# A change to a kernel

A Trainium2 kernel in Tile. Each change is traced through the code before it is run; then its result is given, and at the end why.

## The kernel

This version passes the check below. Parts that the changes do not touch are left out, as marked.

~~~python
from contextlib import ExitStack, contextmanager
import numpy as np
import concourse.bass as bass
import concourse.tile as tile
from concourse import mybir
from concourse._compat import with_exitstack
F32 = mybir.dt.float32
F16 = mybir.dt.float16
BF16 = mybir.dt.bfloat16
I32 = mybir.dt.int32
AF = mybir.ActivationFunctionType
ALU = mybir.AluOpType
AX = mybir.AxisListType
P = 128
D = 128
LN_EPS = 1e-5
BN_EPS = 1e-5
G = 8
W = 152
AHEAD = 3
BEHIND = 1
CB = 4
KG = 65
UE = 256
UT = UE // P
UG = P * G // UE
WC = 256
WOVER = 32
QB = 7
class Plan:
    def __init__(self, n_nodes: int, n_edges: int):
        self.n_nodes, self.n_edges = n_nodes, n_edges
        self.windows, u = [], 0
        while u < UG * KG:
            n = 1
            while u + n < UG * KG and self.reach(u * UE, (u + n + 1) * UE) <= WC:
                n += 1
            self.windows.append((u, n))
            u += n
    def reach(self, a: int, b: int) -> float:
        nodes = self.n_nodes * ((b / self.n_edges) ** 2 - (a / self.n_edges) ** 2)
        return nodes * (1 + 4 / (b - a) ** 0.5) + 2
    def below(self, e: int) -> int:
        q = e / self.n_edges
        return int(self.n_nodes * (q * q - 8 * q * (q * (1 - q) / self.n_edges) ** 0.5)) - 1
    def above(self, e: int) -> int:
        q = e / self.n_edges
        return int(self.n_nodes * (q * q + 8 * q * (q * (1 - q) / self.n_edges) ** 0.5)) + 2
    def unit(self, u: int) -> int:
        return min(WOVER, int(2 * np.ceil(self.reach(u * UE, (u + 1) * UE) / 2)))
    def group(self, s: int) -> int:
        b = min((s + 1) * P * G, self.n_edges)
        return min(W, int(8 * np.ceil(self.reach(s * P * G, b) / 8)))
def runs(widths):
    first = 0
    for i in range(1, len(widths) + 1):
        if i == len(widths) or widths[i] != widths[first]:
            yield first, i - first, widths[first]
            first = i
@with_exitstack
def gnn_kernel(ctx: ExitStack, tc: tile.TileContext, t: dict, out: bass.AP):
    nc = tc.nc
    x, src, dst, edge_attr = t["x"], t["src"], t["dst"], t["edge_attr_128"]
    N, E = x.shape[0], src.shape[0]
    NB = -(-N // P)
    NF = N // P
    assert N % P and E % G == 0
    GE = P * G
    NGF = E // GE
    RP = (E - NGF * GE) // G
    assert RP > 0
    NG = NGF + 1
    assert NG <= P and KG < NGF
    NCH = -(-NB // CB)
    NX = N // P
    LX = max(q for q in range(1, 7) if NX % q == 0)
    NW = -(-N // W)
    NU, NUA = KG * UG, NG * UG
    NT = KG * G
    NQ = -(-NB // QB)
    assert NB == NQ * QB
    plan = Plan(N, E)
    windows = plan.windows
    window_of = {u: c for c, (a, n) in enumerate(windows) for u in range(a, a + n)}
    pairs = [min(2, len(windows) - c) for c in range(0, len(windows), 2)]
    CODES = NB * max(plan.unit(u) for u in range(NU))
    MID = CODES // 2
    const = ctx.enter_context(tc.tile_pool(name="const", bufs=1))
    big = ctx.enter_context(tc.tile_pool(name="big", bufs=1))
    dram = ctx.enter_context(tc.tile_pool(name="dram", bufs=1, space=bass.MemoryType.DRAM))
    ps_e = ctx.enter_context(tc.tile_pool(name="ps_e", bufs=2, space=bass.MemoryType.PSUM))
    ps_c = ctx.enter_context(tc.tile_pool(name="ps_c", bufs=1, space=bass.MemoryType.PSUM))
    psum = ctx.enter_context(ExitStack())
    ps_a = psum.enter_context(tc.tile_pool(name="ps_a", bufs=3, space=bass.MemoryType.PSUM))
    ps_n = psum.enter_context(tc.tile_pool(name="ps_n", bufs=1, space=bass.MemoryType.PSUM))
    small = ctx.enter_context(tc.tile_pool(name="small", bufs=3))
    work = ctx.enter_context(tc.tile_pool(name="work", bufs=3))
    edge = ctx.enter_context(tc.tile_pool(name="edge", bufs=3))
    acc = big.tile([P, N + WC], F32)
    srcs = big.tile([P, NG * G], I32)
    dloc = big.tile([P, NG, G], F32)
    slo = big.tile([P, NT], F32)
    code = big.tile([P, NT], F32)
    brow = const.tile([1, NG], I32)
    hrow = const.tile([1, len(windows)], I32)
    urow = const.tile([1, NU], I32)
    wrow = const.tile([1, NG], I32)
    total = const.tile([1, 1], I32)
    tables = [dram.tile([N, D], F32, name=f"table{i}") for i in range(4)]
    resid = dram.tile([N, D], F32, name="resid")
    counts = [dram.tile([P, NQ, n, QB, WC], F16, name=f"counts{c}") for c, n in enumerate(pairs)]
    def chunks():
        for c in range(NCH):
            b0 = c * CB
            n0 = b0 * P
            yield c, b0, n0, min(CB * P, N - n0)
    def rows_io(eng, view, tl, b0, w, store):
        n0, nb = b0 * P, w // P
        pairs = []
        if nb:
            pairs.append((view[n0 : n0 + nb * P].rearrange("(b p) d -> p b d", p=P), tl[:, :nb, :]))
        if w % P:
            pairs.append((view[n0 + nb * P : n0 + w], tl[: w % P, nb, :]))
        for d, s in pairs:
            eng.dma_start(d, s) if store else eng.dma_start(s, d)
    def load_nodes(view, b0, w):
        xs = work.tile([P, CB, D], F32, name="xs", bufs=4)
        if w % P:
            nc.vector.memset(xs[:, w // P, :], 0.0)
        rows_io(nc.sync, view, xs, b0, w, False)
        return xs
    def by_group(pool, v, name):
        a = pool.tile([NG, GE], I32, name=name)
        m = NGF // 32 * 32
        nc.vector.memset(a[m:], -1)
        nc.sync.dma_start(a[:m], v[: m * GE].rearrange("(g e) -> g e", e=GE))
        nc.sync.dma_start(a[m:NGF], v[m * GE : NGF * GE].rearrange("(g e) -> g e", e=GE))
        nc.sync.dma_start(a[NGF:, : E - NGF * GE], v[NGF * GE :].rearrange("(o e) -> o e", o=1))
        return a
    depth = [0]
    @contextmanager
    def in_order(*more_engines):
        with ExitStack() as stack:
            if not depth[0]:
                stack.enter_context(tc.manual_schedule(engines={
                    mybir.EngineType.DVE, mybir.EngineType.PE, mybir.EngineType.Activation,
                    *more_engines}))
            depth[0] += 1
            yield
            depth[0] -= 1
# ... lines 151 to 153 left out
    pre = first.enter_context(tc.tile_pool(name="prep", bufs=1))
    def first_rows(v):
        return (v[: P * NX].rearrange("(p b) d -> p b d", p=P),
                v[P * NX :].rearrange("(p b) d -> p b d", b=1))
    x_rows, x_over = first_rows(x)
    table_rows, table_over = first_rows(tables[0])
    x_first = pre.tile([P, NX, D], F32)
    x_last = pre.tile([N - P * NX, 1, D], F32)
# ... lines 162 to 168 left out
    chunk_ends = [n0 + w for _, _, n0, w in chunks()]
    def reached(end, places, edges):
        return next((at for at in places if plan.below(at * edges) >= end), None)
    gine_ends = {e: reached(e, range(1, NG), GE) for e in chunk_ends}
# ... lines 173 to 175 left out
    diff = const.tile([P, P], I32)
    nc.gpsimd.iota(diff, pattern=[[1, P]], base=0, channel_multiplier=-1)
    ident = const.tile([P, P], F32)
    nc.vector.tensor_scalar(ident, diff, 0.0, None, op0=ALU.is_equal)
    ident16 = const.tile([P, P], F16)
    nc.vector.tensor_copy(ident16, ident)
    ident_b = const.tile([P, P], BF16)
    nc.vector.tensor_copy(ident_b, ident)
    iota = const.tile([P, W], F32)
    nc.gpsimd.iota(iota, pattern=[[1, W]], base=0, channel_multiplier=0,
                   allow_small_or_imprecise_dtypes=True)
    numbers = ps_c.tile([P, 2 * 512], F32)
    cols = numbers[:, 2 * 512 - W :]
    nc.vector.tensor_copy(cols, iota)
    more = const.tile([P, NW], F32)
    nc.gpsimd.iota(more, pattern=[[W, NW]], base=W, channel_multiplier=0,
                   allow_small_or_imprecise_dtypes=True)
    ones = const.tile([1, P], F32)
    nc.vector.memset(ones, 1.0)
    eps_ln = const.tile([P, 1], F32)
    nc.vector.memset(eps_ln, LN_EPS)
    eps_bn = const.tile([P, 1], F32)
    nc.vector.memset(eps_bn, BN_EPS)
    nc.vector.memset(acc[:, N:], 0.0)
    def bank_a():
        return ps_a.tile([P, 512], F32, name="pa")
    def bank_e():
        return ps_e.tile([P, 512], F32, name="pe")
    def bank_n():
        return ps_n.tile([P, 512], F32, name="pn")
    def norm(xs, store):
        n, nb = xs.shape[0], xs.shape[1]
        st = small.tile([P, 6, 6], F32, name="st")
        mv = small.tile([P, 6, 2], F32, name="mv")
        for j in range(nb):
            nc.vector.bn_stats(st[:n, j, :], xs[:, j, :])
        for j in range(nb):
            nc.vector.bn_aggr(mv[:n, j, :], st[:n, j, :])
        rs = small.tile([P, 2, 6], F32, name="rs")
        nc.scalar.activation(rs[:n, 0, :nb], mv[:n, :nb, 1], AF.Sqrt, bias=eps_ln[:n], scale=1.0)
        def finish():
            nc.vector.reciprocal(rs[:n, 0, :nb], rs[:n, 0, :nb])
            nc.vector.scalar_tensor_tensor(rs[:n, 1, :nb], mv[:n, :nb, 0], -1.0, rs[:n, 0, :nb],
                                           op0=ALU.mult, op1=ALU.mult)
            for j in range(nb):
                bias, scale = rs[:n, 1, j : j + 1], rs[:n, 0, j : j + 1]
                if j < (nb + 1) // 2:
                    nc.scalar.activation(xs[:, j, :], xs[:, j, :], AF.Relu, bias=bias, scale=scale)
                else:
                    nc.gpsimd.tensor_scalar(xs[:, j, :], xs[:, j, :], scale, bias, op0=ALU.mult,
                                            op1=ALU.add)
            if nb > 1:
                late = xs[:, (nb + 1) // 2 :]
                nc.gpsimd.tensor_scalar_max(late, late, 0.0)
            store()
        return finish
    def product(bank, w_t, rhs, w):
        p = bank()
        nc.tensor.matmul(p[:, :w], w_t, rhs, start=True, stop=True)
        return p[:, :w]
    def rows_of(bank, z, w):
        pt = bank().rearrange("p (b d) -> p b d", d=D)
        for j in range(-(-w // P)):
            n = min(P, w - j * P)
            nc.tensor.transpose(pt[:n, j, :], z[:, j * P : j * P + n], ident)
        return pt
    def parts_of(w):
        if w // P:
            yield P, slice(0, w // P)
        if w % P:
            yield w % P, slice(w // P, w // P + 1)
    def staged(*stages, over=None):
        with in_order():
            steps = Steps(stages)
            for chunk in list(chunks()) if over is None else over:
                steps.begin(chunk)
                steps.step()
            steps.end()
    class Steps:
        def __init__(self, stages):
            self.stages, self.under_way = stages, []
        def begin(self, chunk):
            self.under_way.append([chunk, 0, None])
        def step(self):
            for at in reversed(self.under_way):
                at[2] = self.stages[at[1]](*at[0], at[2])
                at[1] += 1
            self.under_way = [at for at in self.under_way if at[1] < len(self.stages)]
        def end(self):
            while self.under_way:
                self.step()
    cols16 = numbers[:, : 2 * 512 - W].bitcast(F16)
    assert CODES <= cols16.shape[-1]
    row = const.tile([P, 1], F32)
    nc.gpsimd.iota(row, pattern=[[0, 1]], base=-MID, channel_multiplier=1,
                   allow_small_or_imprecise_dtypes=True)
    for b in range(0, CODES, P):
        n = min(P, CODES + CODES % 2 - b)
        blk = small.tile([P, P], F16, name="blk")
        nc.vector.tensor_scalar(blk, ident, 0.0, float(b), op0=ALU.mult, op1=ALU.add)
        nc.vector.tensor_scalar(blk, blk, row, None, op0=ALU.add)
        nc.tensor.transpose(cols16[:, b : b + n], blk[:n], ident16[:n, :n])
    def transposed(f, j, step, n):
        p_t = bank_a()
        v = f[:n, j : j + (P - 1) * step + 1 : step]
        nc.tensor.transpose(p_t[:, :n], v, ident[:n, :n])
        return p_t[:, :n]
    sg = pre.tile([NG, GE], F32)
    nc.vector.tensor_copy(sg, si)
    for j in range(G):
        nc.vector.tensor_scalar_max(srcs_g[:, :, j], transposed(sg, j, G, NG), 0.0)
    def norm_first(b, got):
        if b < NX:
            xs, to = x_first[:, b : b + LX], table_rows[:, b : b + LX]
        else:
            xs, to = x_last[:], table_over
        return norm(xs, lambda: nc.sync.dma_start(to, xs))
    staged(norm_first, lambda b, finish: finish(), over=[(b,) for b in range(0, NX + 1, LX)])
    with tc.tile_pool(name="prep2", bufs=1) as pre2:
        dg = pre.tile([NG, GE], F32)
        nc.vector.tensor_copy(dg, di)
        high = pre2.tile([NG, GE], F32)
        nc.vector.tensor_scalar(high, dg, 0.0, 1.0e6, op0=ALU.is_lt, op1=ALU.mult)
        nc.vector.tensor_add(high, high, dg)
        ends = pre2.tile([NG, 3 + 2 * UG], F32)
# ... lines 301 to 305 left out
        steps = pre2.tile([NG, GE - 1], F32)
        nc.vector.tensor_tensor(steps, high[:, 1:], high[:, : GE - 1], ALU.subtract)
        nc.vector.tensor_reduce(ends[:, 2:3], steps, AX.X, ALU.min)
        span = pre2.tile([NG, 1], F32)
        nc.vector.tensor_tensor(span, ends[:, 1:2], ends[:, 0:1], ALU.subtract)
        reach = pre2.tile([NG, NW], F32)
        extra = pre2.tile([NG, 1], F32)
        nc.vector.tensor_scalar(reach, more[:NG, :], span, None, op0=ALU.is_le, op1=ALU.add,
                                accum_out=extra)
        def in_rows(cols, name):
            p_r = bank_e()
            for i, col in enumerate(cols):
                nc.tensor.matmul(p_r[:1, i * NG : (i + 1) * NG], col, ident[:NG, :NG],
                                 start=True, stop=True)
            r = pre2.tile([1, len(cols), NG], F32, name=name)
            nc.vector.tensor_copy(r.rearrange("o c g -> o (c g)"), p_r[:1, : len(cols) * NG])
            return r
# ... lines 323 to 325 left out
        lo_u = pre2.tile([1, NUA], F32)
        nc.vector.tensor_copy(lo_u.rearrange("o (g h) -> o g h", h=UG), lo_r.rearrange("o h g -> o g h"))
        hi_u = pre2.tile([1, NUA], F32)
# ... lines 329 to 332 left out
        room = pre2.tile([1, NUA], F32)
        diff_r = pre2.tile([1, NUA], F32)
        bad = pre2.tile([1, 7], F32)
        def worst(i, n):
            nc.vector.tensor_reduce(bad[:, i : i + 1], diff_r[:, :n], AX.X, ALU.max)
# ... lines 338 to 347 left out
        first_u = pre2.tile([1, NU], F32)
# ... lines 349 to 364 left out
        for i, (u, end) in enumerate(early):
# ... lines 366 to 370 left out
        some = pre2.tile([1, 1], F32)
        nc.vector.tensor_reduce(some, bad, AX.X, ALU.max)
        nc.vector.tensor_scalar(total, some, 0.0, None, op0=ALU.is_ge)
        nc.vector.tensor_tensor(diff_r[:, :NU], lo_u[:, :NU], first_u, ALU.subtract)
        nc.vector.tensor_scalar(urow, diff_r[:, :NU], float(WC - 1), 0.0, op0=ALU.min, op1=ALU.max)
        def spread(r, n):
            p_b = bank_e()
            nc.tensor.matmul(p_b[:, :n], ones, r, start=True, stop=True)
            return p_b[:, :n]
        base_all = pre2.tile([P, NG], F32)
# ... lines 381 to 383 left out
        def by_tile(f, name):
            v = pre2.tile([P, KG, G], F32, name=name)
            for j in range(G):
                nc.vector.tensor_copy(v[:, :, j], transposed(f, j * P, 1, KG))
            return v
        s_t = by_tile(sg, "s_t").rearrange("p g j -> p (g j)")
        d_t = by_tile(dg, "d_t")
        block_i = pre2.tile([P, NT], I32)
        nc.vector.tensor_copy(block_i, s_t)
        nc.vector.tensor_scalar(block_i, block_i, 7, None, op0=ALU.arith_shift_right)
        block = pre2.tile([P, NT], F32)
# ... lines 395 to 407 left out
    vrows = const.tile([12, D], F32)
    at, r = {}, 0
# ... lines 410 to 413 left out
        at[name] = r
# ... lines 415 to 417 left out
    vcols = const.tile([P, 12], F32)
    nc.vector.tensor_copy(vcols, p_v[:, :12])
    def vec(name, layer=0):
        return vcols[:, at[name] + layer : at[name] + layer + 1]
    w0 = {}
    for name in ("L0_gnn_W1", "L0_gnn_W2"):
        w0[name] = const.tile([D, 2, D], F32, name=name)
        nc.sync.dma_start(w0[name], t[name].rearrange("l i o -> i l o"))
    w1 = {}
    for name in ("w1a", "w1b", "w2a", "w2b"):
        raw = small.tile([D, D], F32, name="wraw")
# ... lines 429 to 431 left out
        w1[name] = const.tile([D, D], F32, name=name)
        nc.vector.tensor_copy(w1[name], p_w[:, :D])
    own = {}
    for name in ("eps1", "eps2"):
        e = t["L1_gnn_" + name]
        own[name] = const.tile([P, 1], F32, name=name)
        nc.sync.dma_start(own[name], bass.AP(tensor=e.tensor, offset=e.offset, ap=[[0, P], [1, 1]]))
        nc.vector.tensor_scalar_add(own[name], own[name], 1.0)
    setup.close()
    full = edge_attr[: NGF * GE].rearrange("(g p j) d -> g p (j d)", p=P, j=G)
    rest = edge_attr[NGF * GE :].rearrange("(p j) d -> p (j d)", j=G)
    def load_rows(pool, g, n):
        rows = pool.tile([P, G, D], F32, name="rows", bufs=AHEAD + 2)
        to = rows.rearrange("p g d -> p (g d)")
        if n < P:
            nc.sync.dma_start(to[:n], rest)
        elif isinstance(g, int):
            nc.sync.dma_start(to, full[g])
        else:
            nc.sync.dma_start(to, full[bass.ds(g, 1)].rearrange("o p f -> (o p) f"))
        return rows
    def gather(table, n, idx):
        g = edge.tile([P, G, D], F32, name="g", bufs=8)
        for j in range(G):
            nc.gpsimd.indirect_dma_start(
                out=g[:n, j, :], out_offset=None, in_=table,
                in_offset=bass.IndirectOffsetOnAxis(ap=idx[:n, j : j + 1], axis=0))
        return g
    def places(dl, w):
        onehot = edge.tile([P, G, W], F32, name="onehot")[:, :, :w]
        nc.vector.tensor_tensor(onehot, cols[:, None, :w].to_broadcast([P, G, w]),
                                dl[:, :, None].to_broadcast([P, G, w]), ALU.is_equal)
        return onehot
    def sums(g, n, onehot, rows):
        if rows is not None:
            nc.vector.tensor_add(g[:n], g[:n], rows[:n])
            nc.scalar.activation(g[:n], g[:n], AF.Relu)
        pe = bank_e()[:, : onehot.shape[-1]]
        for j in range(G):
            nc.tensor.matmul(pe, g[:n, j, :], onehot[:n, j, :], start=j == 0, stop=j == G - 1)
        return pe
    class Places:
        def __init__(self, row, most):
            self.row, self.most, self.got = row, most, {}
        def ready(self, s):
            if s not in self.got:
                e = min(s + 8, self.row.shape[-1])
                _, got = nc.values_load_multi_w_load_instructions(
                    self.row[0:1, s:e], engines=[mybir.EngineType.DVE], min_val=0, max_val=self.most)
                self.got = dict(zip(range(s, e), got))
        def at(self, s, w):
            self.ready(s)
            return bass.ds(self.got[s], w)
    class Columns(Places):
        def __init__(self, bases):
            super().__init__(bases, N)
            self.late = []
        def add(self, s, sums):
            a = acc[:, self.at(s, sums.shape[-1])]
            nc.vector.tensor_add(a, a, sums)
        def later(self, s, sums, behind):
            self.late.append((s, sums))
            while len(self.late) > behind:
                self.add(*self.late.pop(0))
    class Counter:
        def __init__(self, pool, zero):
            self.pool, self.zero = pool, zero
            self.at = Places(urow, WC - 1)
            self.wins, self.late, self.chores = {}, [], []
            for c in range(2):
                self.clear(c)
            while self.chores:
                self.chores.pop(0)()
        def clear(self, c):
            if c < len(windows):
                win = self.wins[c] = self.pool.tile([P, NB, WC + WOVER], F16, name="win", bufs=2)
                flat = win.rearrange("p b w -> p (b w)").bitcast(F32)
                n = flat.shape[-1] // NQ
                for q in range(NQ):
                    self.chores.append(lambda v=flat[:, q * n : (q + 1) * n], n=n: nc.scalar.copy(
                        v, self.zero.to_broadcast([P, n])))
        def store(self, c):
            to = counts[c // 2][:, :, c % 2]
            v = self.wins[c].rearrange("p (q b) w -> p q b w", b=QB)[:, :, :, :WC]
            for q in range(NQ):
                self.chores.append(lambda q=q: nc.sync.dma_start(to[:, q], v[:, q]))
        def flush(self):
            while self.late:
                u, b, n, w, pa = self.late.pop(0)
                v = self.wins[window_of[u]][:, b : b + n, self.at.at(u, w)]
                nc.vector.tensor_add(v, v, pa[:, : n * w].rearrange("p (b w) -> p b w", w=w))
        def count(self, u):
            w = plan.unit(u)
            width = NB * w
            los, ats = [], []
            for j in range(UT):
                col = u * UT + j
                lo_j = self.pool.tile([P, P], F16, name="lo_j", bufs=2 * UT)
                nc.vector.tensor_scalar(lo_j, cols16[:, MID : MID + P], slo[:, col : col + 1], None,
                                        op0=ALU.is_equal)
                at_j = self.pool.tile([P, CODES], F16, name="at_j", bufs=2 * UT)
                nc.vector.tensor_scalar(at_j[:, :width], cols16[:, :width], code[:, col : col + 1],
                                        None, op0=ALU.is_equal)
                los.append(lo_j)
                ats.append(at_j)
            self.at.ready(max(u - 1, 0))
            self.flush()
            most = 512 // w
            per = -(-NB // -(-NB // most))
            for b in range(0, NB, per):
                n = min(per, NB - b)
                pa = bank_a()
                for j in range(UT):
                    nc.tensor.matmul(pa[:, : n * w], los[j], ats[j][:, b * w : (b + n) * w],
                                     start=j == 0, stop=j == UT - 1)
                self.late.append((u, b, n, w, pa))
            c = window_of[u]
            a, n = windows[c]
            if u == a and c:
                self.store(c - 1)
            if u == a + n // 2 and c:
                self.clear(c + 1)
            for _ in range(2 if u + 1 < a + n else len(self.chores)):
                if self.chores:
                    self.chores.pop(0)()
        def end(self):
            self.flush()
            self.store(len(windows) - 1)
            while self.chores:
                self.chores.pop(0)()
    def begin(table):
        for c, b0, n0, w in chunks():
            h = load_nodes(table, b0, w)
            pt = bank_a()
            for j in range(-(-w // P)):
                nc.tensor.transpose(pt[:, j * P : (j + 1) * P], h[:, j, :], ident)
            nc.scalar.copy(acc[:, n0 : n0 + w], pt[:, :w])
    def split(table, xp):
        def high(c, b0, n0, w, got):
            h = load_nodes(table, b0, w)
            b = slice(b0, b0 - (-w // P))
            nc.scalar.copy(xp[0][:, b], h[:, : -(-w // P)])
            return h[:, : -(-w // P)], b
        def middle(c, b0, n0, w, got):
            h, b = got
            nc.vector.tensor_tensor(h, h, xp[0][:, b], ALU.subtract)
            nc.scalar.copy(xp[1][:, b], h)
            return got
        def low(c, b0, n0, w, got):
            h, b = got
            nc.vector.tensor_tensor(xp[2][:, b], h, xp[1][:, b], ALU.subtract)
        staged(high, middle, low)
    def begin_of_parts(c, b0, n0, w, xp, scale):
        pt = bank_e()
        for j in range(-(-w // P)):
            for i in range(3):
                nc.tensor.matmul(pt[:, j * P : (j + 1) * P], xp[i][:, b0 + j, :], ident_b,
                                 start=i == 0, stop=i == 2)
        nc.scalar.activation(acc[:, n0 : n0 + w], pt[:, :w], AF.Copy, scale=scale)
    def gine_edges(pool, l, counter, nodes):
        table = tables[l]
        with in_order():
            if l == 0:
                begin(table)
            rows = {}
            steps, rest = Steps(nodes), list(chunks())
            cs = Columns(brow)
            half = min((a for a, _ in windows), key=lambda a: abs(2 * a - NU))
            first, last = (0, half) if l == 0 else (half, NU)
            u = first
            for s in range(NG):
                n = P if s < NGF else RP
                for r in range(s if s else 0, min(s + AHEAD + 1, NG)):
                    if r not in rows:
                        rows[r] = load_rows(pool, r, P if r < NGF else RP)
                g = gather(table, n, srcs[:, s * G : (s + 1) * G])
                onehot = places(dloc[:, s, :], plan.group(s))
                while u < last and (u - first) * (NG - 2) < (s + 1) * (last - first):
                    counter.count(u)
                    u += 1
                cs.ready(max(s - BEHIND, 0))
                cs.later(s, sums(g, n, onehot, rows.pop(s)), BEHIND)
                rows[s] = None
                steps.step()
                ready = gine_ends[rest[0][2] + rest[0][3]]
                if ready is not None and ready <= s + 1 - BEHIND:
                    steps.begin(rest.pop(0))
            counter.flush()
            while cs.late:
                cs.add(*cs.late.pop(0))
            for chunk in rest:
                steps.begin(chunk)
                steps.step()
            steps.end()
            if l:
                counter.end()
        anew(table, None, pool, nodes)
    def gin_edges(pool, l, nodes):
        table = tables[2 + l]
        xp = [pool.tile([P, NB, D], BF16, name=f"xp{i}") for i in range(3)]
        split(table, xp)
        with in_order():
            steps, rest = Steps(nodes), list(chunks())
            cs, ch = Columns(brow), Columns(hrow)
            pieces = [(c, q) for c in range(len(pairs)) for q in range(NQ)]
            own_terms = list(chunks()) if l == 0 else []
            done = 0
            def begin_nodes(s):
                c = done // NQ
                u = windows[2 * c][0] if c < len(pairs) else NU
                for chunk in list(rest):
                    end = chunk[2] + chunk[3]
                    counted, gathered = counted_ends[end], gine_ends[end]
                    by_counts = counted is not None and u >= counted
                    by_groups = gathered is not None and s >= gathered and (
                        u == NU or chunk[2] >= gathered_from)
# ... lines 648 to 652 left out
            def piece(c, q):
                nonlocal pa
                n = pairs[c]
                piece_t = pool.tile([P, QB * 2 * WC], F16, name="piece", bufs=5)
                flat = piece_t[:, : n * QB * WC]
                nc.sync.dma_start(flat, counts[c][:, q].rearrange("p n b w -> p (n b w)"))
                v = flat.rearrange("p (n b w) -> p n b w", b=QB, w=WC)
                if q == 0:
                    pa = bank_a()[:, : n * WC].rearrange("p (n w) -> p n w", w=WC)
                if q == NQ - 1:
                    ch.ready(2 * c)
                for b in range(QB):
                    for i in range(3):
                        nc.tensor.matmul(pa, xp[i][:, q * QB + b, :], v[:, :, b, :],
                                         start=q + b + i == 0,
                                         stop=q == NQ - 1 and b == QB - 1 and i == 2)
                if q == NQ - 1:
                    for k in range(n):
                        ch.add(2 * c + k, pa[:, k, :])
            def pieces_to(n):
                nonlocal done
                while done < min(n, len(pieces)):
                    piece(*pieces[done])
                    done += 1
                    for _ in range(5):
                        if own_terms:
                            begin_of_parts(*own_terms.pop(0), xp, own[f"eps{l + 1}"])
            for s in range(KG, NG):
                n = P if s < NGF else RP
                g = gather(table, n, srcs[:, s * G : (s + 1) * G])
                onehot = places(dloc[:, s, :], plan.group(s))
                pieces_to(max(3, -(-(s - KG + 1) * len(pieces) // (NG - KG - 1))))
                cs.ready(max(s - BEHIND, KG))
                cs.later(s, sums(g, n, onehot, None), BEHIND)
                steps.step()
                begin_nodes(s + 1 - BEHIND)
            while cs.late:
                cs.add(*cs.late.pop(0))
            for chunk in rest:
                steps.begin(chunk)
                steps.step()
            steps.end()
        anew(table, own[f"eps{l + 1}"], None, nodes)
    def anew(table, scale, pool, nodes):
        def own_term(rows, n, n0):
            h = work.tile([P, CB, D], F32, name="xs", bufs=4)
            nc.sync.dma_start(h[:n, 0, :], rows)
            pt = bank_a()
            nc.tensor.transpose(pt[:, :n], h[:n, 0, :], ident[:n, :n])
            to = acc[:, n0 : n0 + n] if isinstance(n0, int) else acc[:, bass.ds(n0, n)]
            nc.scalar.activation(to, pt[:, :n], AF.Copy, scale=1.0 if scale is None else scale)
        def of_windows(g, n):
            col = g * G
            idx = small.tile([P, G], I32, name="idx")
            dl = small.tile([P, G], F32, name="dl")
            if isinstance(g, int):
                nc.vector.tensor_copy(idx, srcs[:, col : col + G])
                nc.vector.tensor_scalar_add(dl, dloc[:, g, :], float(W))
                at_g = slice(g, g + 1)
            else:
                nc.vector.tensor_copy(idx, srcs[:, bass.ds(col, G)])
                nc.vector.tensor_scalar_add(
                    dl, dloc.rearrange("p g j -> p (g j)")[:, bass.ds(col, G)], float(W))
                at_g = bass.ds(g, 1)
            k = nc.values_load(wrow[0:1, at_g], min_val=1, max_val=NW)
            b = nc.values_load(brow[0:1, at_g], engines=[mybir.EngineType.DVE],
                               min_val=0, max_val=N)
            with tc.For_i(0, k) as i:
                nc.vector.tensor_scalar_add(dl, dl, -float(W))
                g_t = gather(table, n, idx)
                pe = sums(g_t, n, places(dl, W), load_rows(pool, g, n) if pool is not None else None)
                at_c = nc.s_assert_within(b + i * W, min_val=0, max_val=N)
                a = acc[:, bass.ds(at_c, W)]
                nc.vector.tensor_add(a, a, pe)
        with tc.If(nc.values_load(total[0:1, 0:1], min_val=0, max_val=1) > 0):
            with tc.For_i(0, NF) as b:
                own_term(table[bass.ds(b * P, P), :], P, b * P)
            own_term(table[NF * P :, :], N - NF * P, NF * P)
            with tc.For_i(0, NGF) as g:
                of_windows(g, P)
            of_windows(NGF, RP)
            staged(*nodes)
    def batch_norm(l):
        st = small.tile([P, NCH, 6], F32, name="bst")
        def first(c, b0, n0, w, got):
            p = product(bank_n, w0["L0_gnn_W1"][:, l, :], acc[:, n0 : n0 + w], w)
            nc.vector.bn_stats(st[:, c, :], p)
            nc.scalar.copy(acc[:, n0 : n0 + w], p)
        def end():
            mv = small.tile([P, 2], F32, name="bmv")
            nc.vector.bn_aggr(mv, st.rearrange("p c s -> p (c s)"))
            bn = small.tile([P, 5], F32, name="bn")
            nc.scalar.activation(bn[:, 0:1], mv[:, 1:2], AF.Sqrt, bias=eps_bn, scale=1.0)
            nc.vector.reciprocal(bn[:, 1:2], bn[:, 0:1])
            nc.vector.tensor_mul(bn[:, 2:3], bn[:, 1:2], vec("L0_gnn_gamma", l))
            nc.vector.tensor_add(bn[:, 3:4], mv[:, 0:1], vec("L0_gnn_b1", l))
            nc.vector.tensor_tensor(bn[:, 3:4], vec("L0_gnn_b1", l), bn[:, 3:4], ALU.subtract)
            nc.vector.tensor_mul(bn[:, 4:5], bn[:, 3:4], bn[:, 2:3])
            nc.vector.tensor_add(bn[:, 4:5], bn[:, 4:5], vec("L0_gnn_beta", l))
            return bn[:, 2:3], bn[:, 4:5]
        return (first,), end
    def store_rows(table, pt, b0, w):
        h = work.tile([P, CB, D], F32, name="h")
        for n, b in parts_of(w):
            nc.vector.tensor_copy(h[:n, b, :], pt[:n, b, :])
        rows_io(nc.sync, table, h, b0, w, True)
    def add_rows(xs, pt, w):
        for n, b in parts_of(w):
            nc.vector.tensor_add(xs[:n, b, :], xs[:n, b, :], pt[:n, b, :])
    def gine_nodes(l, scale, bias):
        def scaled(c, b0, n0, w, got):
            y = work.tile([P, CB * P], F32, name="y", bufs=2)
            nc.scalar.activation(y[:, :w], acc[:, n0 : n0 + w], AF.Relu, bias=bias, scale=scale)
            return y
        def second(c, b0, n0, w, y):
            p = product(bank_e, w0["L0_gnn_W2"][:, l, :], y[:, :w], w)
            z = acc[:, n0 : n0 + w] if l == 0 else work.tile([P, CB * P], F32, name="z", bufs=2)[:, :w]
            nc.scalar.activation(z, p, AF.Relu, bias=vec("L0_gnn_b2", l))
            return z
        def rows(c, b0, n0, w, z):
            return rows_of(bank_a, z, w)
        def residual(c, b0, n0, w, pt):
            xs = load_nodes(x, b0, w)
            add_rows(xs, pt, w)
            rows_io(nc.sync, resid, xs, b0, w, True)
            return norm(xs[:, : -(-w // P)],
                        lambda: rows_io(nc.sync, tables[2], xs, b0, w, True))
        if l == 0:
            staged(scaled, second, rows,
                   lambda c, b0, n0, w, pt: store_rows(tables[1], pt, b0, w))
        else:
            staged(scaled, second, rows, residual, lambda c, b0, n0, w, finish: finish())
    with tc.tile_pool(name="gine", bufs=1) as gine:
        zero = gine.tile([P, 1], F32)
        nc.vector.memset(zero, 0.0)
        counter = Counter(gine, zero)
        for l in range(2):
            stages, end = batch_norm(l)
            gine_edges(gine, l, counter, stages)
            gine_nodes(l, *end())
    psum.close()
    ps_a = psum.enter_context(tc.tile_pool(name="ps_p", bufs=2, space=bass.MemoryType.PSUM))
    ps_n = psum.enter_context(tc.tile_pool(name="ps_m", bufs=2, space=bass.MemoryType.PSUM))
    def gin_nodes(l):
        k = str(l + 1)
        def hidden(c, b0, n0, w, got):
            p = product(bank_n, w1[f"w{k}a"], acc[:, n0 : n0 + w], w)
            y = work.tile([P, CB * P], F32, name="y", bufs=2)
            nc.scalar.activation(y[:, :w], p, AF.Relu, bias=vec(f"L1_gnn_b{k}a"))
            return y
        def second(c, b0, n0, w, y):
            p = product(bank_n, w1[f"w{k}b"], y[:, :w], w)
            z = work.tile([P, CB * P], F32, name="z", bufs=2)[:, :w]
            nc.scalar.activation(z, p, AF.Identity if l else AF.Relu, bias=vec(f"L1_gnn_b{k}b"))
            if l == 0:
                nc.scalar.activation(acc[:, n0 : n0 + w], z, AF.Copy, scale=own["eps2"])
            return z
        def table_3(c, b0, n0, w, z):
            store_rows(tables[3], rows_of(bank_n, z, w), b0, w)
        def result(c, b0, n0, w, z):
            xs = load_nodes(resid, b0, w)
            add_rows(xs, rows_of(bank_n, z, w), w)
            rows_io(nc.sync, out, xs, b0, w, True)
        return hidden, second, (result if l else table_3)
    with tc.tile_pool(name="gin", bufs=1) as gin:
        for l in range(2):
            gin_edges(gin, l, gin_nodes(l))
_INS = ["x", "src", "dst", "edge_attr_128",
        "L0_gnn_W1", "L0_gnn_b1", "L0_gnn_gamma", "L0_gnn_beta", "L0_gnn_W2", "L0_gnn_b2",
        "L1_gnn_w1a", "L1_gnn_b1a", "L1_gnn_w1b", "L1_gnn_b1b", "L1_gnn_eps1",
        "L1_gnn_w2a", "L1_gnn_b2a", "L1_gnn_w2b", "L1_gnn_b2b", "L1_gnn_eps2"]
def kernel(**inputs):
    import concourse.bacc as bacc
    from concourse.bass_utils import run_bass_kernel_spmd
    nc = bacc.Bacc("TRN2", target_bir_lowering=False, num_devices=1)
    arrays, args = {}, {}
    for name in _INS:
        a = np.asarray(inputs[name])
        a = np.ascontiguousarray(a.reshape(1) if a.ndim == 0 else a)
        arrays[f"in_{name}"] = a
        args[name] = nc.dram_tensor(f"in_{name}", a.shape, mybir.dt.from_np(a.dtype),
                                    kind="ExternalInput").ap()
    out = nc.dram_tensor("out", arrays["in_x"].shape, F32, kind="ExternalOutput").ap()
# ... lines 836 to 840 left out
~~~

## The check

Each version is built for the chip and then run in the instruction-level simulator with its race detector on. The run must end, and the outputs must be finite and agree with the reference within bounds. A version can fail by a data race, a semaphore race, a deadlock, NaN or inf, wrong values, a read of memory that it has not written, or a refusal by the build. The simulator fills memory that was never written with NaN and refuses most reads of bytes that still belong to an earlier tile. Tile gives a tile its slot at its first write; tiles of one tag take their slots in the order in which the code first writes them, while other ready work may be reordered; a deadlock over slots is found when the kernel is built.

## Change 1, to the kernel above

~~~diff
--- before.py
+++ after.py
@@ -20,12 +20,12 @@
 AHEAD = 3
 BEHIND = 1
 CB = 4
-KG = 65
+KG = 70
 UE = 256
 UT = UE // P
 UG = P * G // UE
 WC = 256
-WOVER = 32
+WOVER = 30
 QB = 7
 class Plan:
     def __init__(self, n_nodes: int, n_edges: int):
@@ -95,7 +95,6 @@
     ps_n = psum.enter_context(tc.tile_pool(name="ps_n", bufs=1, space=bass.MemoryType.PSUM))
     small = ctx.enter_context(tc.tile_pool(name="small", bufs=3))
     work = ctx.enter_context(tc.tile_pool(name="work", bufs=3))
-    edge = ctx.enter_context(tc.tile_pool(name="edge", bufs=3))
     acc = big.tile([P, N + WC], F32)
     srcs = big.tile([P, NG * G], I32)
     dloc = big.tile([P, NG, G], F32)
@@ -106,7 +105,8 @@
     urow = const.tile([1, NU], I32)
     wrow = const.tile([1, NG], I32)
     total = const.tile([1, 1], I32)
-    tables = [dram.tile([N, D], F32, name=f"table{i}") for i in range(4)]
+    tables = [dram.tile([N, D], F32, name=f"table{i}") for i in range(3)]
+    tables.append(dram.tile([N, 3 * D], BF16, name="table3"))
     resid = dram.tile([N, D], F32, name="resid")
     counts = [dram.tile([P, NQ, n, QB, WC], F16, name=f"counts{c}") for c, n in enumerate(pairs)]
     def chunks():
@@ -123,8 +123,8 @@
             pairs.append((view[n0 + nb * P : n0 + w], tl[: w % P, nb, :]))
         for d, s in pairs:
             eng.dma_start(d, s) if store else eng.dma_start(s, d)
-    def load_nodes(view, b0, w):
-        xs = work.tile([P, CB, D], F32, name="xs", bufs=4)
+    def load_nodes(pool, view, b0, w):
+        xs = pool.tile([P, CB, D], F32, name="xs", bufs=4 if pool is work else 8)
         if w % P:
             nc.vector.memset(xs[:, w // P, :], 0.0)
         rows_io(nc.sync, view, xs, b0, w, False)
@@ -255,6 +255,8 @@
         def __init__(self, stages):
             self.stages, self.under_way = stages, []
         def begin(self, chunk):
+            if any(not at[1] for at in self.under_way):
+                self.step()
             self.under_way.append([chunk, 0, None])
         def step(self):
             for at in reversed(self.under_way):
@@ -450,15 +452,21 @@
         else:
             nc.sync.dma_start(to, full[bass.ds(g, 1)].rearrange("o p f -> (o p) f"))
         return rows
-    def gather(table, n, idx):
-        g = edge.tile([P, G, D], F32, name="g", bufs=8)
+    def in_parts(table):
+        return table.shape[-1] == 3 * D
+    def gather(pool, table, n, idx):
+        if in_parts(table):
+            g = pool.tile([P, G, 3 * D], BF16, name="g", bufs=5)
+        else:
+            g = pool.tile([P, G, D], F32, name="g", bufs=8 if pool is edge else 6)
         for j in range(G):
             nc.gpsimd.indirect_dma_start(
                 out=g[:n, j, :], out_offset=None, in_=table,
                 in_offset=bass.IndirectOffsetOnAxis(ap=idx[:n, j : j + 1], axis=0))
         return g
-    def places(dl, w):
-        onehot = edge.tile([P, G, W], F32, name="onehot")[:, :, :w]
+    def places(pool, table, dl, w):
+        onehot = pool.tile([P, G, W], BF16 if in_parts(table) else F32, name="onehot",
+                           bufs=3)[:, :, :w]
         nc.vector.tensor_tensor(onehot, cols[:, None, :w].to_broadcast([P, G, w]),
                                 dl[:, :, None].to_broadcast([P, G, w]), ALU.is_equal)
         return onehot
@@ -467,8 +475,10 @@
             nc.vector.tensor_add(g[:n], g[:n], rows[:n])
             nc.scalar.activation(g[:n], g[:n], AF.Relu)
         pe = bank_e()[:, : onehot.shape[-1]]
-        for j in range(G):
-            nc.tensor.matmul(pe, g[:n, j, :], onehot[:n, j, :], start=j == 0, stop=j == G - 1)
+        terms = [(j, f) for j in range(G) for f in range(0, g.shape[-1], D)]
+        for j, f in terms:
+            nc.tensor.matmul(pe, g[:n, j, f : f + D], onehot[:n, j, :], start=(j, f) == terms[0],
+                             stop=(j, f) == terms[-1])
         return pe
     class Places:
         def __init__(self, row, most):
@@ -561,33 +571,39 @@
                 self.chores.pop(0)()
     def begin(table):
         for c, b0, n0, w in chunks():
-            h = load_nodes(table, b0, w)
+            h = load_nodes(work, table, b0, w)
             pt = bank_a()
             for j in range(-(-w // P)):
                 nc.tensor.transpose(pt[:, j * P : (j + 1) * P], h[:, j, :], ident)
             nc.scalar.copy(acc[:, n0 : n0 + w], pt[:, :w])
     def split(table, xp):
+        def part(b, i):
+            return xp[:, b, i * D : (i + 1) * D]
         def high(c, b0, n0, w, got):
-            h = load_nodes(table, b0, w)
+            h = load_nodes(work, table, b0, w)[:, : -(-w // P)]
             b = slice(b0, b0 - (-w // P))
-            nc.scalar.copy(xp[0][:, b], h[:, : -(-w // P)])
-            return h[:, : -(-w // P)], b
+            nc.scalar.copy(part(b, 0), h)
+            return h, b
         def middle(c, b0, n0, w, got):
             h, b = got
-            nc.vector.tensor_tensor(h, h, xp[0][:, b], ALU.subtract)
-            nc.scalar.copy(xp[1][:, b], h)
+            nc.vector.tensor_tensor(h, h, part(b, 0), ALU.subtract)
+            nc.scalar.copy(part(b, 1), h)
             return got
         def low(c, b0, n0, w, got):
             h, b = got
-            nc.vector.tensor_tensor(xp[2][:, b], h, xp[1][:, b], ALU.subtract)
+            nc.vector.tensor_tensor(part(b, 2), h, part(b, 1), ALU.subtract)
         staged(high, middle, low)
-    def begin_of_parts(c, b0, n0, w, xp, scale):
+    def load_parts(table, xp):
+        nc.vector.memset(xp[:, NB - 1], 0.0)
+        for c, b0, n0, w in chunks():
+            rows_io(nc.sync, table, xp[:, b0 : b0 - (-w // P)], b0, w, False)
+    def of_parts(xp, b, nb, scale, to):
         pt = bank_e()
-        for j in range(-(-w // P)):
+        for j in range(nb):
             for i in range(3):
-                nc.tensor.matmul(pt[:, j * P : (j + 1) * P], xp[i][:, b0 + j, :], ident_b,
-                                 start=i == 0, stop=i == 2)
-        nc.scalar.activation(acc[:, n0 : n0 + w], pt[:, :w], AF.Copy, scale=scale)
+                nc.tensor.matmul(pt[:, j * P : (j + 1) * P], xp[:, b + j, i * D : (i + 1) * D],
+                                 ident_b, start=i == 0, stop=i == 2)
+        nc.scalar.activation(to, pt[:, : to.shape[-1]], AF.Copy, scale=scale)
     def gine_edges(pool, l, counter, nodes):
         table = tables[l]
         with in_order():
@@ -604,8 +620,8 @@
                 for r in range(s if s else 0, min(s + AHEAD + 1, NG)):
                     if r not in rows:
                         rows[r] = load_rows(pool, r, P if r < NGF else RP)
-                g = gather(table, n, srcs[:, s * G : (s + 1) * G])
-                onehot = places(dloc[:, s, :], plan.group(s))
+                g = gather(edge, table, n, srcs[:, s * G : (s + 1) * G])
+                onehot = places(edge, table, dloc[:, s, :], plan.group(s))
                 while u < last and (u - first) * (NG - 2) < (s + 1) * (last - first):
                     counter.count(u)
                     u += 1
@@ -625,11 +641,11 @@
             steps.end()
             if l:
                 counter.end()
-        anew(table, None, pool, nodes)
+        anew(edge, table, None, pool, nodes)
     def gin_edges(pool, l, nodes):
         table = tables[2 + l]
-        xp = [pool.tile([P, NB, D], BF16, name=f"xp{i}") for i in range(3)]
-        split(table, xp)
+        xp = pool.tile([P, NB, 3 * D], BF16, name="xp")
+        (load_parts if in_parts(table) else split)(table, xp)
         with in_order():
             steps, rest = Steps(nodes), list(chunks())
             cs, ch = Columns(brow), Columns(hrow)
@@ -663,7 +679,7 @@
                     ch.ready(2 * c)
                 for b in range(QB):
                     for i in range(3):
-                        nc.tensor.matmul(pa, xp[i][:, q * QB + b, :], v[:, :, b, :],
+                        nc.tensor.matmul(pa, xp[:, q * QB + b, i * D : (i + 1) * D], v[:, :, b, :],
                                          start=q + b + i == 0,
                                          stop=q == NQ - 1 and b == QB - 1 and i == 2)
                 if q == NQ - 1:
@@ -676,11 +692,12 @@
                     done += 1
                     for _ in range(5):
                         if own_terms:
-                            begin_of_parts(*own_terms.pop(0), xp, own[f"eps{l + 1}"])
+                            _, b0, n0, w = own_terms.pop(0)
+                            of_parts(xp, b0, -(-w // P), own[f"eps{l + 1}"], acc[:, n0 : n0 + w])
             for s in range(KG, NG):
                 n = P if s < NGF else RP
-                g = gather(table, n, srcs[:, s * G : (s + 1) * G])
-                onehot = places(dloc[:, s, :], plan.group(s))
+                g = gather(pool, table, n, srcs[:, s * G : (s + 1) * G])
+                onehot = places(pool, table, dloc[:, s, :], plan.group(s))
                 pieces_to(max(3, -(-(s - KG + 1) * len(pieces) // (NG - KG - 1))))
                 cs.ready(max(s - BEHIND, KG))
                 cs.later(s, sums(g, n, onehot, None), BEHIND)
@@ -692,14 +709,20 @@
                 steps.begin(chunk)
                 steps.step()
             steps.end()
-        anew(table, own[f"eps{l + 1}"], None, nodes)
-    def anew(table, scale, pool, nodes):
+        anew(pool, table, own[f"eps{l + 1}"], None, nodes)
+    def anew(pool, table, scale, edge_rows, nodes):
         def own_term(rows, n, n0):
+            to = acc[:, n0 : n0 + n] if isinstance(n0, int) else acc[:, bass.ds(n0, n)]
+            if in_parts(table):
+                h = pool.tile([P, CB, 3 * D], BF16, name="h16", bufs=2)
+                nc.vector.memset(h[:, 0, :], 0.0)
+                nc.sync.dma_start(h[:n, 0, :], rows)
+                of_parts(h, 0, 1, scale, to)
+                return
             h = work.tile([P, CB, D], F32, name="xs", bufs=4)
             nc.sync.dma_start(h[:n, 0, :], rows)
             pt = bank_a()
             nc.tensor.transpose(pt[:, :n], h[:n, 0, :], ident[:n, :n])
-            to = acc[:, n0 : n0 + n] if isinstance(n0, int) else acc[:, bass.ds(n0, n)]
             nc.scalar.activation(to, pt[:, :n], AF.Copy, scale=1.0 if scale is None else scale)
         def of_windows(g, n):
             col = g * G
@@ -719,8 +742,9 @@
                                min_val=0, max_val=N)
             with tc.For_i(0, k) as i:
                 nc.vector.tensor_scalar_add(dl, dl, -float(W))
-                g_t = gather(table, n, idx)
-                pe = sums(g_t, n, places(dl, W), load_rows(pool, g, n) if pool is not None else None)
+                g_t = gather(pool, table, n, idx)
+                rows = load_rows(edge_rows, g, n) if edge_rows is not None else None
+                pe = sums(g_t, n, places(pool, table, dl, W), rows)
                 at_c = nc.s_assert_within(b + i * W, min_val=0, max_val=N)
                 a = acc[:, bass.ds(at_c, W)]
                 nc.vector.tensor_add(a, a, pe)
@@ -759,20 +783,22 @@
     def add_rows(xs, pt, w):
         for n, b in parts_of(w):
             nc.vector.tensor_add(xs[:n, b, :], xs[:n, b, :], pt[:n, b, :])
-    def gine_nodes(l, scale, bias):
+    def gine_nodes(l, pool, scale, bias):
         def scaled(c, b0, n0, w, got):
             y = work.tile([P, CB * P], F32, name="y", bufs=2)
             nc.scalar.activation(y[:, :w], acc[:, n0 : n0 + w], AF.Relu, bias=bias, scale=scale)
             return y
         def second(c, b0, n0, w, y):
             p = product(bank_e, w0["L0_gnn_W2"][:, l, :], y[:, :w], w)
-            z = acc[:, n0 : n0 + w] if l == 0 else work.tile([P, CB * P], F32, name="z", bufs=2)[:, :w]
+            z = acc[:, n0 : n0 + w]
+            if l:
+                z = work.tile([P, CB * P], F32, name="z", bufs=2)[:, :w]
             nc.scalar.activation(z, p, AF.Relu, bias=vec("L0_gnn_b2", l))
             return z
         def rows(c, b0, n0, w, z):
             return rows_of(bank_a, z, w)
         def residual(c, b0, n0, w, pt):
-            xs = load_nodes(x, b0, w)
+            xs = loaded.pop(c)
             add_rows(xs, pt, w)
             rows_io(nc.sync, resid, xs, b0, w, True)
             return norm(xs[:, : -(-w // P)],
@@ -781,19 +807,30 @@
             staged(scaled, second, rows,
                    lambda c, b0, n0, w, pt: store_rows(tables[1], pt, b0, w))
         else:
-            staged(scaled, second, rows, residual, lambda c, b0, n0, w, finish: finish())
-    with tc.tile_pool(name="gine", bufs=1) as gine:
+            loaded, ahead = {}, list(chunks())
+            def load(c, b0, n0, w, got):
+                while ahead and len(loaded) < 6:
+                    k, b, _, n = ahead.pop(0)
+                    loaded[k] = load_nodes(pool, x, b, n)
+                return scaled(c, b0, n0, w, got)
+            staged(load, second, rows, residual, lambda c, b0, n0, w, finish: finish())
+    with tc.tile_pool(name="edge", bufs=1) as edge, tc.tile_pool(name="gine", bufs=1) as gine:
         zero = gine.tile([P, 1], F32)
         nc.vector.memset(zero, 0.0)
         counter = Counter(gine, zero)
         for l in range(2):
             stages, end = batch_norm(l)
             gine_edges(gine, l, counter, stages)
-            gine_nodes(l, *end())
+            if l == 0:
+                with in_order():
+                    gine_nodes(l, None, *end())
+    residuals = ctx.enter_context(tc.tile_pool(name="residuals", bufs=1))
+    with in_order():
+        gine_nodes(1, residuals, *end())
     psum.close()
     ps_a = psum.enter_context(tc.tile_pool(name="ps_p", bufs=2, space=bass.MemoryType.PSUM))
     ps_n = psum.enter_context(tc.tile_pool(name="ps_m", bufs=2, space=bass.MemoryType.PSUM))
-    def gin_nodes(l):
+    def gin_nodes(l, pool):
         k = str(l + 1)
         def hidden(c, b0, n0, w, got):
             p = product(bank_n, w1[f"w{k}a"], acc[:, n0 : n0 + w], w)
@@ -807,16 +844,29 @@
             if l == 0:
                 nc.scalar.activation(acc[:, n0 : n0 + w], z, AF.Copy, scale=own["eps2"])
             return z
-        def table_3(c, b0, n0, w, z):
-            store_rows(tables[3], rows_of(bank_n, z, w), b0, w)
+        def high_part(c, b0, n0, w, z):
+            pt = rows_of(bank_n, z, w)
+            h = work.tile([P, CB, D], F32, name="h")
+            h16 = pool.tile([P, CB, 3 * D], BF16, name="h16", bufs=2)
+            for n, b in parts_of(w):
+                nc.scalar.copy(h16[:n, b, :D], pt[:n, b, :])
+                nc.vector.tensor_tensor(h[:n, b, :], pt[:n, b, :], h16[:n, b, :D], ALU.subtract)
+            return h, h16
+        def other_parts(c, b0, n0, w, got):
+            h, h16 = got
+            for n, b in parts_of(w):
+                nc.scalar.copy(h16[:n, b, D : 2 * D], h[:n, b, :])
+                nc.vector.tensor_tensor(h16[:n, b, 2 * D :], h[:n, b, :], h16[:n, b, D : 2 * D],
+                                        ALU.subtract)
+            rows_io(nc.sync, tables[3], h16, b0, w, True)
         def result(c, b0, n0, w, z):
-            xs = load_nodes(resid, b0, w)
+            xs = load_nodes(residuals, resid, b0, w)
             add_rows(xs, rows_of(bank_n, z, w), w)
             rows_io(nc.sync, out, xs, b0, w, True)
-        return hidden, second, (result if l else table_3)
-    with tc.tile_pool(name="gin", bufs=1) as gin:
-        for l in range(2):
-            gin_edges(gin, l, gin_nodes(l))
+        return (hidden, second, result) if l else (hidden, second, high_part, other_parts)
+    for l in range(2):
+        with tc.tile_pool(name=f"gin{l}", bufs=1) as gin:
+            gin_edges(gin, l, gin_nodes(l, gin))
 _INS = ["x", "src", "dst", "edge_attr_128",
         "L0_gnn_W1", "L0_gnn_b1", "L0_gnn_gamma", "L0_gnn_beta", "L0_gnn_W2", "L0_gnn_b2",
         "L1_gnn_w1a", "L1_gnn_b1a", "L1_gnn_w1b", "L1_gnn_b1b", "L1_gnn_eps1",
~~~

### Trace

1. The hunks, in order.
- Constants: `KG` 65→70 changes `NT`, `NU`, `slo`, `code`, `urow`, `windows`, `pairs`, `counts`. `WOVER` 32→30 changes `plan.unit` and the width of `win`.
- The early `edge` pool goes; it returns around `gine` with bufs=1 and explicit counts per tag.
- `tables[3]` becomes a BF16 DRAM tile [N, 384].
- `load_nodes` takes a pool: 4 slots in `work`, 8 elsewhere.
- `Steps.begin` may step first.
- `gather`, `places` and `sums` gain a BF16 three-part form.
- `split` writes one `xp` [P, NB, 384]. `load_parts` and `of_parts` are new.
- `anew` takes a pool and gets an `h16` own term.
- `gine_nodes` gets load-ahead in `residuals`, and runs inside `in_order`.
- `gin_nodes` has four stages for l=0. `gin0` and `gin1` are separate pools.

2. Sizes. N and E are not printed. The asserts and constants fit N=6250, E=100000 (an assumption): NB=49, NQ=7, NGF=97, NG=98, RP=84, N mod 128 = 106, NCH=13. Then NU=280 and NT=560.

3. Are unit widths safe for the three `ps_a` slots? At u=259 `reach` is about 21.3·1.25+2=28.6, giving 30. At u=279 it is about 30.6, which would round to 32; 512//32=16 gives four `pa` banks per unit. All four are held in `self.late` until the next `flush`, against bufs=3. The new `WOVER = 30` caps it: 512//30=17, three pieces of 17, 17 or 15 blocks, and 17·30=510 columns in one bank. Three slots suffice because `self.flush()` precedes the next `bank_a()`.

4. Could the cap lose counts? `urow` is clamped to 0..255, so the slice ends at 285 at most, within 256+30=286. The lines of the overflow test are partly left out; `total` selects `anew`, which rebuilds `acc` without counts. Clearing: 49·286 F16 = 7007 fp32, divided by 7 = 1001 exactly. CODES = 1470, below 1744, the same as before.

5. Other uses of KG. `transposed(f, j * P, 1, KG)` reads 70 partitions of 98 and writes 70 columns. In `gin_edges`, `NG - KG - 1` = 27, and at s=96 the ceiling 27·len/27 reaches every piece. At s=70 `pieces_to` does at least 3 pieces, popping 15≥13 own terms, before the first `ch.add` (seventh piece) and before any `cs.add`. The own terms still come first.

6. `windows` may change in number. At a window's first unit `store(c - 1)` follows `flush`; `clear(c + 1)` is queued behind it in the same `chores` list, and the window's last unit drains that list. The two `win` slots are therefore written only after the stores that release them are issued. An odd count leaves a last pair of 1, handled by `n = pairs[c]`.

7. `Steps.begin`: can two fresh chunks share a step? If one has `at[1] == 0`, a step runs first. `step` goes through `reversed(self.under_way)`, newest first: hidden(c), second(c-1), high_part(c-2), other_parts(c-3). `y` holds c and c-1: 2 slots. `z` holds c-1 and c-2: 2 slots. `h16` holds c-2 and c-3: 2 slots, and the store of c-4 was issued a step earlier. `h` has 3. Each `pn` bank is read within its own stage, so two circulate. The extra step runs hidden only for chunks already declared ready. `begin_nodes` and the lines defining `counted_ends` are partly left out; nothing printed conflicts.

8. BF16 parts. `h16[:, :D]` = bf16(z), `h` = z − that, the middle is bf16(h), and the last is the remainder: about 24 bits. The subtraction has one PSUM input and one SBUF input; the Trainium skill's PSUM page allows VectorE only one tensor input from PSUM, which holds. Outputs go to SBUF, so the 4-byte PSUM write rule is untouched. The last chunk uses 106 rows and stores exactly 106.

9. Who writes `xp` before its reads? l=0: `split` writes all three parts; `h` has zeros in rows 106..127 from the `load_nodes` memset. l=1: `load_parts` memsets block 48 in full, then the loads fill blocks 0..47 and 106 rows of block 48. The matmuls over 128 partitions thus see no unwritten byte. Gather rows of 384 BF16 match `g[:n, j, :]`.

10. `sums`: 8·3=24 matmuls into one bank, start only at `terms[0]`, stop at the last. Both operands are BF16 for table 3, and F32 gives `f=0` only. `g[:n]` and `onehot[:n]` cover just n=84 rows at the end. `rows` is None whenever the table is in parts.

11. `of_parts`: each block closes its three-matmul group before the next starts. A later start clears bits, not data, so finished columns stay. In `own_term`, `h[:, 0, :]` is zeroed before the DMA of n rows; `to.shape[-1]` is 128 or 106. `ps_e` has two slots, and no `late` sum is pending at s=70 when own terms run.

12. Load-ahead in `gine_nodes(1)`. load(0) brings chunks 0..5. residual(0) pops at step 3; load(4) brings 6, with 1..6 loaded and 0 awaiting finish: 7. load(5) brings 7: eight live. load(6) needs slot 0; `finish()` for chunk 0 with its stores was issued in step 4. Chunk 12, with a DVE memset, arrives at load(10) and needs tile 4, finished in step 8. No circular wait. `loaded.pop(c)` always finds its key.

13. `in_order` around both `gine_nodes` calls also pins `end()`. Its chain runs DVE, ACT, DVE in program order, with every input traced earlier. Two `pa` tiles live in rows/residual against 3 slots.

14. Space, in bytes per partition. Big: 26024+3136+3136+2240+2240=36776. Work: 8192+6144+4096+4096=22528. Const about 9470, small about 4240. Base about 73010. Gine: 56056+11760+1024+20480+4=89324; edge: 32768+14592=47360. Sum about 209700 against about 208 KiB. Against the earlier version the change is −392 for `win`, +320 for `slo` and `code`, +80 for `urow`: nearly nil. Gin0: 37632+35840+24576+14592+6144=118784, with `residuals` 16384 = 135168, less than gine plus edge's 136684. Gin1: 37632+35840+30720+7296+6144=117632. All fit, narrowly. Padding could take some of the 3 KiB, but the peak phase is the one that already fitted.

15. Names and pool lifetimes. `edge` is bound by the `with` before any `gather`; in gin `pool is edge` is false, so 6 slots. `end` and `stages` survive the loop with l=1, and `bst` lives in `small`. `residuals` opens after gine and edge close, and `result` uses it with the same 8 slots. `psum.close()` comes after the last `ps_a` use of gine.

16. Weighing. No fault was found in the printed lines. The riskiest new access is the full-partition read of `xp` block 48 in gin1, closed by `nc.vector.memset(xp[:, NB - 1], 0.0)`. The next risks are the narrow SBUF margin and the left-out readiness lines under KG=70. The forecast is a pass.

Verdict before the run: it passes the check (chance of passing: 84 in 100).

### Result

The version passed the check. It also gave the right result on a Trainium2 chip.

## Why change 1 passed

A near version deadlocked:

~~~text
DeadlockException: Deadlock detected!
Tile xs_26077 (needed by I-26078, InstDMACopy from kernel.py::125) is waiting for a slot of tag 'xs' (without tag= or offset=, a tile's tag is its name) of pool 'residuals' (bufs=8); all of that tag's slots are held by xs_24247, xs_24572, xs_24682, xs_25055, xs_25220, xs_25520, xs_25630, xs_25990.
Tile h16_22436 (needed by I-22437, InstTensorCopy from kernel.py::850) is waiting for a slot of tag 'h16' (without tag= or offset=, a tile's tag is its name) of pool 'gin0' (bufs=2); all of that tag's slots are held by h16_22413, h16_22427.
If the tiles on a line above must be live at the same time, raise bufs= for their tag or give some of them another tag.
[cut]
~~~

From that version to this one:

~~~diff
--- before.py
+++ after.py
@@ -256,4 +256,6 @@
             self.stages, self.under_way = stages, []
         def begin(self, chunk):
+            if any(not at[1] for at in self.under_way):
+                self.step()
             self.under_way.append([chunk, 0, None])
         def step(self):
~~~

The weakest place is the two-slot tag `h16`. `step()` runs the newest chunk first, so `high_part` of later chunks precedes `other_parts` of an older one.

With one fresh chunk per step, a step takes one new `h16` while one older tile is live: two slots suffice. The rule comes from the code and the message: a third `high_part` traced before the oldest `other_parts` needs a third slot.

The near version lacks `if any(not at[1] for at in self.under_way): self.step()`, so chunks begun together advance together. Its message has `h16_22436` waiting at the `InstTensorCopy` of `high_part`, with `h16_22413` and `h16_22427` holding both slots. Likely one chunk was a stage ahead of a pair. The release of the oldest tile needs `nc.scalar.copy(h16[:n, b, D : 2 * D], h[:n, b, :])`, which stands later in the ordered Activation stream than the blocked copy.

`y` and `z` also have two slots, but the reads that release them are on PE, which can likely move on and free them. The one Activation read of `z`, the scaled copy into `acc`, stands directly behind its write. The wait on `xs_26077` is likely a consequence, since it belongs to the later `result`.

The earlier kernel was protected by having no `h16`: its `table_3` finished in one stage.

The trace in hindsight. The forecast was right. Step 7 decided it: it quotes the `at[1] == 0` guard and counts two live `h16` tiles, c-2 and c-3. It did not say what happens without the guard.

Step 12 is false at "load(5) brings 7: eight live": `finish()` of chunk 0 ran in step 4, so tiles 1 to 7 are live, seven. Its conclusion stands.

Step 16 names `xp` block 48 as the riskiest access; the near run points to `h16` instead.

The sizes in steps 2 to 5 and 14 rest on assumed N and E and recount correctly under them. Steps 4 and 7 lean on left-out lines. The pass settles the readiness doubt and the space doubt for the build; the chip run gave the right result.

To carry over. When a newest-first software pipeline gains a stage, count the slots of each tag with several chunks begun before one step. Check whether the instruction that frees a slot stands behind the waiting write on the same ordered engine.
